# Expert weights of the feed-forward phase moved into token-phase SBUF and loaded earlier; f1 ring split into an early and a late buffer

A Trainium2 kernel in raw Bass, reviewed for correctness before it was run.

## The reference

~~~python
import numpy as np
import jax
import jax.numpy as jnp
def _softmax(x, axis=-1):
    return jax.nn.softmax(x, axis=axis)
def _gelu(x):
    return jax.nn.gelu(x, approximate=True)
def _silu(x):
    return jax.nn.silu(x)
def _sigmoid(x):
    return jax.nn.sigmoid(x)
def _layernorm(x, axis=-1, eps=1e-05):
    m = jnp.mean(x, axis=axis, keepdims=True)
    v = jnp.var(x, axis=axis, keepdims=True)
    return (x - m) / jnp.sqrt(v + eps)
def _scatter_add(tgt, idx, src, axis=0):
    return tgt.at[idx].add(src)
def _segment_sum(src, seg, n):
    return jax.ops.segment_sum(src, seg, n)
kernel_name = 'mk_vit_tower_d1_tok_img1024_r4_d5178e'
def setup_inputs(seed: int=0):
    np.random.seed(seed)
    _w = jnp.asarray
    def _rec_inputs():
        import jax
        import jax.numpy as jnp
        _rk = jax.random.key(seed)
        x = -0.000125008 + 0.999885 * jax.random.normal(jax.random.fold_in(_rk, 1), (4, 512, 256, 4), jnp.float32)
        return x
    x = _rec_inputs()
    def _L0_tok_setup():
        import jax, jax.numpy as jnp
        import numpy as np
        key = jax.random.key(seed)
        k1, k2, k3 = jax.random.split(key, 3)
        B, H, I, O, Dp1 = (4, 512, 256, 256, 4)
        x = jax.random.normal(k1, (B, H, I, Dp1), dtype=jnp.float32)
        weight = 0.1 * jax.random.normal(k2, (O, Dp1), dtype=jnp.float32)
        weighted_sum = 0.1 * jax.random.normal(k3, (O, I), dtype=jnp.float32)
        return {'x': x, 'weight': weight, 'weighted_sum': weighted_sum}
    _L0_tok_all = _L0_tok_setup()
    _L0_tok_in = {k: v for k, v in _L0_tok_all.items() if k in ('weight', 'weighted_sum')}
    del _L0_tok_all
    def _L0_attn_setup():
        import jax, jax.numpy as jnp
        import numpy as np
        DIM = 256
        HEADS = 16
        HEAD_DIM = DIM // HEADS
        K = 13
        NS = K // 2
        SCALE = HEAD_DIM ** (-0.5)
        key = jax.random.key(seed)
        ks = jax.random.split(key, 5)
        B, L = (2, 1024)
        x = jax.random.normal(ks[0], (B, L, DIM), jnp.float32)
        qkv_w = jax.random.normal(ks[1], (3 * DIM, DIM), jnp.float32) * 0.02
        qkv_b = jnp.zeros((3 * DIM,), jnp.float32)
        rpb = jax.random.normal(ks[2], (HEADS, 2 * K - 1), jnp.float32) * 0.02
        proj_w = jax.random.normal(ks[3], (DIM, DIM), jnp.float32) * 0.02
        proj_b = jnp.zeros((DIM,), jnp.float32)
        return dict(x=x, qkv_w=qkv_w, qkv_b=qkv_b, rpb=rpb, proj_w=proj_w, proj_b=proj_b)
    _L0_attn_all = _L0_attn_setup()
    _L0_attn_in = {k: v for k, v in _L0_attn_all.items() if k in ('qkv_w', 'qkv_b', 'rpb', 'proj_w', 'proj_b')}
    del _L0_attn_all
    def _L0_ffn_setup():
        import jax, jax.numpy as jnp
        import numpy as np
        DM = 256
        NEXPERTS = 32
        EXPERTSETS = 4
        EXPERTSIZE = 32
        BATCH, SEQ = (4, 512)
        key = jax.random.key(seed)
        k0, k1, k2, k3 = jax.random.split(key, 4)
        scale = 0.02
        x = jax.random.normal(k0, (BATCH, SEQ, DM), jnp.float32)
        controller = jax.random.normal(k1, (DM, NEXPERTS, EXPERTSETS), jnp.float32) * scale
        f1 = jax.random.normal(k2, (DM, NEXPERTS, EXPERTSETS, EXPERTSIZE), jnp.float32) * scale
        bias = jnp.zeros((NEXPERTS, EXPERTSETS, EXPERTSIZE), jnp.float32)
        f2 = jax.random.normal(k3, (NEXPERTS, EXPERTSETS, EXPERTSIZE, DM), jnp.float32) * scale
        return {'x': x, 'controller': controller, 'f1': f1, 'bias': bias, 'f2': f2}
    _L0_ffn_all = _L0_ffn_setup()
    _L0_ffn_in = {k: v for k, v in _L0_ffn_all.items() if k in ('controller', 'f1', 'bias', 'f2')}
    del _L0_ffn_all
    return {'x': x, 'L0_tok_weight': _L0_tok_in['weight'], 'L0_tok_weighted_sum': _L0_tok_in['weighted_sum'], 'L0_attn_qkv_w': _L0_attn_in['qkv_w'], 'L0_attn_qkv_b': _L0_attn_in['qkv_b'], 'L0_attn_rpb': _L0_attn_in['rpb'], 'L0_attn_proj_w': _L0_attn_in['proj_w'], 'L0_attn_proj_b': _L0_attn_in['proj_b'], 'L0_ffn_controller': _L0_ffn_in['controller'], 'L0_ffn_f1': _L0_ffn_in['f1'], 'L0_ffn_bias': _L0_ffn_in['bias'], 'L0_ffn_f2': _L0_ffn_in['f2']}
def reference(x, L0_tok_weight, L0_tok_weighted_sum, L0_attn_qkv_w, L0_attn_qkv_b, L0_attn_rpb, L0_attn_proj_w, L0_attn_proj_b, L0_ffn_controller, L0_ffn_f1, L0_ffn_bias, L0_ffn_f2):
    import jax
    import jax.numpy as jnp
    def _L0_tok_ref(x, weight, weighted_sum):
        import jax, jax.numpy as jnp
        import numpy as np
        return jnp.einsum('bhid,oi,od->bho', x, weighted_sum, weight)
    def _L0_attn_ref(x, qkv_w, qkv_b, rpb, proj_w, proj_b):
        import jax, jax.numpy as jnp
        import numpy as np
        DIM = 256
        HEADS = 16
        HEAD_DIM = DIM // HEADS
        K = 13
        NS = K // 2
        SCALE = HEAD_DIM ** (-0.5)
        B, L, C = x.shape
        qkv = (x @ qkv_w.T + qkv_b).reshape(B, L, 3, HEADS, HEAD_DIM).transpose(2, 0, 3, 1, 4)
        q, k, v = (qkv[0] * SCALE, qkv[1], qkv[2])
        i = jnp.arange(L)
        ni = jnp.clip(i - NS, 0, L - K)
        pi = NS + jnp.where(i < NS, NS - i, 0) + jnp.where(i + NS >= L, L - i - 1 - NS, 0)
        j = jnp.arange(K)
        nbr = ni[:, None] + j[None, :]
        bidx = pi[:, None] + j[None, :]
        kg = k[:, :, nbr, :]
        vg = v[:, :, nbr, :]
        attn = jnp.einsum('bhld,bhlkd->bhlk', q, kg) + rpb[:, bidx][None]
        attn = jax.nn.softmax(attn, axis=-1)
        out = jnp.einsum('bhlk,bhlkd->bhld', attn, vg)
        out = out.transpose(0, 2, 1, 3).reshape(B, L, C)
        return out @ proj_w.T + proj_b
    def _L0_ffn_ref(x, controller, f1, bias, f2):
        import jax, jax.numpy as jnp
        import numpy as np
        DM = 256
        NEXPERTS = 32
        EXPERTSETS = 4
        EXPERTSIZE = 32
        BATCH, SEQ = (4, 512)
        B, L, d = x.shape
        t = controller.shape[1]
        g = L // t
        grouped = x.reshape(B, g, t, d)
        logits = jnp.einsum('bgtd,des->bgtes', grouped, controller)
        tie = jnp.linspace(0.0, 1e-06, t, dtype=logits.dtype).reshape(t, 1, 1)
        logits = logits + tie
        perm = (logits == jnp.max(logits, axis=-3, keepdims=True)).astype(x.dtype)
        perm = jax.lax.stop_gradient(perm)
        dispatched = jnp.einsum('bgtd,bgtes->bgesd', grouped, perm)
        inner = jax.nn.relu(jnp.einsum('bgesd,desf->bgesf', dispatched, f1) + bias)
        intermediate = jnp.einsum('bgesf,esfd->bgesd', inner, f2)
        out = jnp.einsum('bgesd,bgtes->bgtd', intermediate, perm)
        return out.reshape(B, L, d)
    h = _L0_tok_ref(x, L0_tok_weight, L0_tok_weighted_sum)
    h = h + _L0_attn_ref(_layernorm(h, axis=-1), L0_attn_qkv_w, L0_attn_qkv_b, L0_attn_rpb, L0_attn_proj_w, L0_attn_proj_b)
    h = h + _L0_ffn_ref(_layernorm(h, axis=-1), L0_ffn_controller, L0_ffn_f1, L0_ffn_bias, L0_ffn_f2)
    return h
_drawn_inputs = setup_inputs
def setup_inputs(seed=0):
    import zlib
    import numpy as np
    out = dict(_drawn_inputs(seed))
    spreads = {'L0_attn_qkv_b': (0.0, 0.1), 'L0_attn_proj_b': (0.0, 0.1), 'L0_ffn_bias': (0.0, 0.1)}
    factors = {'L0_attn_rpb': 7.167}
    for name, (base, spread) in spreads.items():
        noise = np.random.default_rng([zlib.crc32(name.encode()), seed]).standard_normal(out[name].shape)
        drawn = base * np.exp(spread * noise) if base else spread * noise
        out[name] = jnp.asarray(drawn.astype(out[name].dtype))
    for name, factor in factors.items():
        out[name] = (out[name] * factor).astype(out[name].dtype)
    return out
~~~

## The kernel before

This version passed the check below.

Parts that the change does not touch are left out, as marked.

~~~python
from contextlib import ExitStack
import numpy as np
import concourse.bass as bass
from concourse import mybir
F32 = mybir.dt.float32
F32R = mybir.dt.float32r
ALU = mybir.AluOpType
ACT = mybir.ActivationFunctionType
AX = mybir.AxisListType
P = 128
BATCH, SEQ, C, TAPS = 4, 512, 256, 4
TILES = SEQ // P
NT = BATCH * TILES
KIN = C * TAPS
HEADS, HD, WIN = 16, 16, 13
RPB = 2 * WIN - 1
BLK = 16
KEYS = 32
NBLK = SEQ // BLK
MASKED = -1.0e38
EPS = 1e-5
GROUP = 32
NG = BATCH * SEQ // GROUP
EXPERTS, FF = 128, 32
ROUND = 8
PREP = (5, 4)
HIGH0 = (4, 3)
SBUF_FROM, SBUF_TO = 2 * 1024, 229344
def key_base(blk):
    return min(max(BLK * blk - 8, 0), SEQ - KEYS)
def neighbourhood(blk, q):
    query = BLK * blk + q
    first = min(max(query - WIN // 2, 0), SEQ - WIN)
    return first - key_base(blk), first - query + WIN - 1
def build(nc, x, w_taps, w_sum, qkv_w, qkv_b, rpb, proj_w, proj_b, controller, f1, f_bias, f2, ties, out):
    x_d = x.rearrange("b (t p) i d -> (b t) p (i d)", p=P)
    out_d = out.rearrange("b (t p) c -> (b t) p c", p=P)
    f1_d = f1.rearrange("(k p) e s f -> p k (e s f)", p=P)
    f2_d = f2.rearrange("e s f d -> (e s f) d")
    v_scratch = nc.dram_tensor("v_scratch", [SEQ, C], F32, kind="Internal").ap()
    tab_scratch = nc.dram_tensor("tab_scratch", [3, 2, BLK, 8, KEYS], F32, kind="Internal").ap()
    with ExitStack() as ctx:
        ctx.enter_context(nc.allow_non_contiguous_dma(reason="small weights and windows"))
        def sem(name):
            return ctx.enter_context(nc.semaphore(name))
        bank = [ctx.enter_context(nc.psum_tensor(f"bank{i}", [P, 512], F32)) for i in range(8)]
        at = [SBUF_FROM]
        def place(name, *shape, dt=F32):
            tensor = nc.alloc_sbuf_tensor_at(name, [P, *shape], dt, offset=at[0])
            at[0] += (4 * int(np.prod(shape)) + 31) // 32 * 32
            assert at[0] <= SBUF_TO, (name, at[0])
            return tensor
        ident = place("ident", P)
        parity = place("parity", 2)
        quarter = place("quarter", 4)
        h = place("h", NT, C)
        xn2 = place("xn2", NT, C)
        permT = place("permT", NT * P)
        f_biasT = place("f_biasT", 32)
        phase_start = at[0]
        x_sb = place("x_sb", TILES, KIN)
        xT_high, xT_low = (place(f"xT_{n}", 2, 8, P, dt=F32R) for n in ("high", "low"))
        w_tok_high, w_tok_low = (place(f"w_tok_{n}", 8, C, dt=F32R) for n in ("high", "low"))
        w_qkv_high, w_qkv_low = (place(f"w_qkv_{n}", 2, 3 * C, dt=F32R) for n in ("high", "low"))
        ctl_high, ctl_low = (place(f"ctl_{n}", 2, EXPERTS, dt=F32R) for n in ("high", "low"))
        xnT_high, xnT_low = (place(f"xnT_{n}", 2, SEQ, dt=F32R) for n in ("high", "low"))
        w_proj = place("w_proj", 2, C)
        h1 = place("h1", TILES, C)
        h2 = place("h2", TILES, C)
        xn = place("xn", TILES, C)
        q_eo = place("q_eo", 2, NBLK, 2, BLK)
        kT = place("kT", 2, SEQ)
        k_bd_from = at[0]
        k_bd = place("k_bd", 2, 4, SEQ)
        v_sb = place("v_sb", TILES, C)
        v_bd_from = at[0]
        v_bd = place("v_bd", NBLK, 4, 2, 32)
        score = place("score", TILES, 4, P)
        probT = place("probT", 2, 4, P)
        even = place("even", 2, 256)
        att = place("att", TILES, 2, P)
        attT = place("attT", 2, 2, P)
        logit = place("logit", SEQ)
        bias_tab = place("bias_tab", 4, 256)
        v_bias = place("v_bias", C)
        p_bias = place("p_bias", C)
        tie = place("tie", GROUP)
        row_max, row_sum, row_inv = (place(f"row_{n}", TILES, 16) for n in ("max", "sum", "inv"))
        stat, stat2 = (place(n, TILES, 6) for n in ("stat", "stat2"))
        mean_var, mean_var2 = (place(n, TILES, 2) for n in ("mean_var", "mean_var2"))
        var_eps, var_eps2, rstd, rstd2, minus_half = (place(n, TILES) for n in ("var_eps", "var_eps2", "rstd", "rstd2", "minus_half"))
        qkv_bc = place("qkv_bc", 4)
        q_scale = place("q_scale", 2)
        q_bias = place("q_bias", 2, 2)
        gmax = place("gmax", SEQ // GROUP)
        at[0] = k_bd_from
        w_sum_sb = place("w_sum_sb", 2, C)
        w_taps_sb = place("w_taps_sb", 2, TAPS)
        ctl_sb = place("ctl_sb", 2, EXPERTS)
        tab_fill = place("tab_fill", 256)
        at[0] = v_bd_from
        w_mix = place("w_mix", 2, C, TAPS)
        qkv_sb = place("qkv_sb", 6, C)
        proj_sb = place("proj_sb", 2, C)
        f_bias_sb = place("f_bias_sb", P)
        at[0] = phase_start
        dispT = place("dispT", 2, EXPERTS, NG)
        at[0] = phase_start
        interT = place("interT", 2, NG, EXPERTS)
        f2_sb = place("f2_sb", 32, C)
        f1_ring = place("f1_ring", 2, 2, 4, ROUND * FF)
        innerT = place("innerT", 32, NG)
        inner_bd = place("inner_bd", 2, 4, 4, NG)
        x_cur_high, x_cur_low = (place(f"x_cur_{n}", 4, C, dt=F32R) for n in ("high", "low"))
        perm_bd = place("perm_bd", 2, 4, P, dt=F32R)
        mixed = place("mixed", 2, 4, C)
        y_sb = place("y_sb", 4, C)
        filled = [sem(f"filled{i}") for i in range(8)]
        copied = [sem(f"copied{i}") for i in range(8)]
        x_loaded = [sem(f"x_loaded{i}") for i in range(TILES)]
        ident_zero, ident_ready, masks_ready = sem("ident_zero"), sem("ident_ready"), sem("masks_ready")
        tok_w_loaded, qkv_w_loaded, vec_loaded = sem("tok_w_loaded"), sem("qkv_w_loaded"), sem("vec_loaded")
        ctl_loaded = sem("ctl_loaded")
        w_mixed, q_consts = sem("w_mixed"), sem("q_consts")
        high_done = [sem(f"high_done{i}") for i in range(2)]
        ctl_high_done, ctl_split = sem("ctl_high_done"), sem("ctl_split")
        x_high_done = sem("x_high_done")
        tab_masked, tab_loaded, tab_spread = sem("tab_masked"), sem("tab_loaded"), sem("tab_spread")
        bd_zeroed, half_set = sem("bd_zeroed"), sem("half_set")
        stat_done, aggr_done, eps_added, rstd_ready = (sem(n) for n in ("stat_done", "aggr_done", "eps_added", "rstd_ready"))
        xn_ready, h_biased = sem("xn_ready"), sem("h_biased")
        k_spread, v_written, v_spread = sem("k_spread"), sem("v_written"), sem("v_spread")
        max_done, shifted, exp_done, sum_done, inv_done = (sem(n) for n in ("max_done", "shifted", "exp_done", "sum_done", "inv_done"))
        even_done, att_scaled = sem("even_done"), sem("att_scaled")
        h2_kept, stat2_done, aggr2_done, eps2_added, rstd2_ready = (sem(n) for n in ("h2_kept", "stat2_done", "aggr2_done", "eps2_added", "rstd2_ready"))
        xn2_ready, xn2_kept = sem("xn2_ready"), sem("xn2_kept")
        gmax_done, perm_done = sem("gmax_done"), sem("perm_done")
        cur_ready = sem("cur_ready")
        f1_loaded = [sem(f"f1_loaded{i}") for i in range(2)]
        f2_loaded = sem("f2_loaded")
        inner_zeroed, inner_spread_a, inner_spread_v = sem("inner_zeroed"), sem("inner_spread_a"), sem("inner_spread_v")
        y_stored = [sem(f"y_stored{i}") for i in range(4)]
        block = ctx.enter_context(nc.Block())
        def high_in(b):
            return 5 + 6 * b
        def jobs_in(b):
            return 5 + 8 * b, 4 + 9 * b, 4 + 8 * b, 2 + 3 * b
        END01, END2, END3, ENDW = 32, 36, 32, 12
        MIX0 = [PREP[0] + END01 + 8, PREP[1] + END01 + 8, END2, END3] + [ENDW + 8 + 2, ENDW + 8 + 2, ENDW + 8, ENDW + 8]
        COMB0 = [n + 4 for n in MIX0]
        @block.sync
        def _(sp):
            def load_x(b, waits):
                for t in range(TILES):
                    if waits is not None:
                        sp.wait_ge(copied[1], waits + t + 1)
                    sp.dma_start(x_sb[:, t, :], x_d[4 * b + t, :, :] if isinstance(b, int) else
                                 x_d[bass.ds(4 * b + t, 1), :, :].rearrange("a p n -> (a p) n")).then_inc(x_loaded[t], 16)
            def spread_kv(b, jw, j2, j3, first):
                for i in (6, 7):
                    sp.wait_ge(copied[i], jw + 1)
                for g in range(4):
                    sp.dma_start(k_bd[32 * g:32 * g + 32, :, g, :], kT[32 * g:32 * g + 32, :, :]).then_inc(k_spread, 16)
                sp.wait_ge(copied[2], j2)
                sp.wait_ge(copied[3], j3)
                if not first:
                    sp.wait_ge(v_spread, 128 * b)
                sp.dma_start(v_scratch.rearrange("(t p) c -> p t c", p=P), v_sb[:, :, :]).then_inc(v_written, 16)
                sp.wait_ge(v_written, 16 * (b + 1))
                for g in range(4):
                    rows = slice(32 * g, 32 * g + 32)
                    inner = bass.AP(v_scratch.tensor, (BLK - 8) * C + 64 * g, [[C, KEYS], [BLK * C, NBLK - 2], [1, 64]])
                    edges = bass.AP(v_scratch.tensor, 64 * g, [[C, KEYS], [(SEQ - KEYS) * C, 2], [1, 64]])
                    v4 = v_bd[rows, :, g, :, :].rearrange("p n a c -> p n (a c)")
                    sp.dma_start(v4[:, 1:NBLK - 1, :], inner).then_inc(v_spread, 16)
                    sp.dma_start(v4[:, 0:NBLK:NBLK - 1, :], edges).then_inc(v_spread, 16)
            sp.dma_start(w_sum_sb[:, :, :], w_sum.rearrange("(o p) i -> p o i", p=P)).then_inc(tok_w_loaded, 16)
            sp.dma_start(w_taps_sb[:, :, :], w_taps.rearrange("(o p) d -> p o d", p=P)).then_inc(tok_w_loaded, 16)
            load_x(0, None)
            sp.dma_start(qkv_sb[:, :, :], qkv_w.rearrange("(r p) c -> p r c", p=P)).then_inc(qkv_w_loaded, 16)
            for r in range(2):
                for a in range(2):
                    sp.dma_start(proj_sb[:, r, a * P:(a + 1) * P].rearrange("p (n d) -> p n d", d=HD),
                                 proj_w[r * P:(r + 1) * P, :].rearrange("p (n a d) -> p a n d", a=2, d=HD)[:, a, :, :]).then_inc(qkv_w_loaded, 16)
            sp.dma_start(f_bias_sb[0:32, :].rearrange("g (j f) -> g j f", j=4),
                         f_bias.rearrange("e s f -> (e s f)").rearrange("(j g f) -> g j f", j=4, g=32)).then_inc(qkv_w_loaded, 16)
            sp.wait_ge(tab_masked, 1)
            sp.dma_start(tab_scratch.rearrange("v a q n r -> (v a q) (n r)"), tab_fill[0:96, :]).then_inc(tab_loaded, 16)
            sp.dma_start(ctl_sb[:, :, :], controller.rearrange("(k p) e s -> p k (e s)", p=P)).then_inc(ctl_loaded, 16)
            sp.dma_start(qkv_bc[:, :], qkv_b.rearrange("(r p) -> p r", p=P)[:, 0:4]).then_inc(vec_loaded, 16)
            for a in range(2):
                sp.dma_start(v_bias[:, :].rearrange("p (g a c) -> p a g c", g=4, a=2)[:, a, :, :],
                             bass.AP(qkv_b.tensor, 2 * C + 128 * a, [[0, P], [32, 4], [1, 32]])).then_inc(vec_loaded, 16)
            sp.dma_start(p_bias[:, :], bass.AP(proj_b.tensor, 0, [[0, P], [1, C]])).then_inc(vec_loaded, 16)
            sp.dma_start(tie[:, :], bass.AP(ties.tensor, 0, [[0, P], [1, GROUP]])).then_inc(vec_loaded, 16)
            sp.wait_ge(tab_loaded, 16)
            runs = 0
            for v, blk in enumerate((0, 1, NBLK - 1)):
                q = 0
                while q < BLK:
                    (r0, s0), n = neighbourhood(blk, q), 1
                    while q + n < BLK and neighbourhood(blk, q + n) == (r0 + n, s0):
                        n += 1
                    row = (v * 2 * BLK + q) * 256 + r0
                    if n == 1:
                        pairs = [(bass.AP(tab_scratch.tensor, row, [[BLK * 256, 2], [KEYS, 8], [1, WIN]]),
                                  bass.AP(rpb.tensor, s0, [[RPB, 2], [2 * RPB, 8], [1, WIN]]))]
                    else:
                        pairs = [(bass.AP(tab_scratch.tensor, row + par * BLK * 256, [[256 + 1, n], [KEYS, 8], [1, WIN]]),
                                  bass.AP(rpb.tensor, par * RPB + s0, [[0, n], [2 * RPB, 8], [1, WIN]])) for par in range(2)]
                    for dst, src in pairs:
                        sp.dma_start(dst, src).then_inc(tab_loaded, 16)
                        runs += 1
                    q += n
            sp.wait_ge(tab_loaded, 16 * (1 + runs))
            for quad in range(4):
                sp.dma_start(bias_tab[:, quad, :], bass.AP(tab_scratch.tensor, 32 * 256, [[0, 4], [256, 32], [1, 256]])).then_inc(tab_spread, 16)
            sp.wait_ge(tab_spread, 64)
            sp.dma_start(bias_tab[0:32, 0, :], bass.AP(tab_scratch.tensor, 0, [[256, 32], [1, 256]])).then_inc(tab_spread, 16)
            sp.dma_start(bias_tab[96:128, 3, :], bass.AP(tab_scratch.tensor, 2 * 32 * 256, [[256, 32], [1, 256]])).then_inc(tab_spread, 16)
            load_x(1, PREP[1])
            sp.wait_ge(bd_zeroed, 2)
            spread_kv(0, 0, 4, 4, True)
            with sp.Fori(0, 2) as b:
                j01, j2, j3, jw = jobs_in(b)
                load_x(b + 2, PREP[1] + j01)
                spread_kv(b + 1, jw + 1, j2 + 8, j3 + 8, False)
            j01, j2, j3, jw = jobs_in(2)
            spread_kv(3, jw + 1, j2 + 8, j3 + 8, False)
            sp.wait_ge(perm_done, BATCH)
            sp.wait_ge(h2_kept, BATCH)
            def load_f1(s, rnd):
                for k in range(2):
                    sp.dma_start(f1_ring[:, s, k, :, :],
                                 f1_d.rearrange("p k (j g n) -> p k j g n", j=4, g=4)[:, k, :, rnd, :]).then_inc(f1_loaded[s], 16)
            for s in range(2):
                load_f1(s, s)
            for j in range(4):
                sp.dma_start(f2_sb[32 * j:32 * j + 32, :, :],
                             f2_d.rearrange("(j g f) d -> j f g d", j=4, g=32)[j]).then_inc(f2_loaded, 16)
            for s in range(2):
                sp.wait_ge(filled[4 + s], ENDW + 8 + 1)
                load_f1(s, 2 + s)
            for t in range(NT):
                sp.wait_ge(copied[2 + t % 2], COMB0[2 + t % 2] + t // 2 + 1)
                sp.dma_start(out_d[t], y_sb[:, t % 4, :]).then_inc(y_stored[t % 4], 16)
            for s in range(4):
                sp.wait_ge(y_stored[s], 16 * (NT // 4))
        @block.tensor
        def _(pe):
            def room(i, job):
                if not (isinstance(job, int) and job == 0):
                    pe.wait_ge(copied[i], job)
            def turn4(i, job, sources):
                room(i, job)
                n = 0
                for s in sources:
                    k, m = s.shape[0], int(np.prod(s.shape[1:]))
                    last = nc.tensor.transpose(bank[i][0:m, n:n + k], s, ident[0:k, 0:k])
                    n += k
                last.then_inc(filled[i], 1)
            def products(out, terms):
                passes = [(lh, rh) for lh, ll, rh, rl in terms] + [(lh, rl) for lh, ll, rh, rl in terms] + \
                         [(ll, rh) for lh, ll, rh, rl in terms]
                for n, (lhs, rhs) in enumerate(passes):
                    last = nc.tensor.matmul(out, lhs, rhs, start=(n == 0), stop=(n == len(passes) - 1))
                return last
            def weights():
                pe.wait_ge(ident_ready, 1)
                pe.wait_ge(w_mixed, 2)
                for n in range(4):
                    turn4(n % 2, n // 2, [w_mix[:, :, :, :].rearrange("p o i d -> p o (i d)")[:, o, k * P:(k + 1) * P]
                                          for k in (2 * n, 2 * n + 1) for o in range(2)])
                pe.wait_ge(qkv_w_loaded, 96)
                for n in range(3):
                    turn4(n % 2, 2 + n // 2, [qkv_sb[:, r, k * P:(k + 1) * P] for r in (2 * n, 2 * n + 1) for k in range(2)])
                turn4(1, 3, [proj_sb[:, o, a * P:(a + 1) * P] for a in range(2) for o in range(2)])
                turn4(0, 4, [f_bias_sb[0:32, :]])
            def turn_x(b, t, j01):
                pe.wait_ge(x_loaded[t], 16 * (b + 1))
                for i in range(2):
                    turn4(i, PREP[i] + j01 + t, [x_sb[:, t, (4 * i + k) * P:(4 * i + k + 1) * P] for k in range(4)])
            def token_products(t, j01, j2, j3):
                i, j = (2, j2) if t % 2 == 0 else (3, j3)
                pe.wait_ge(copied[0], PREP[0] + j01 + t + 1)
                pe.wait_ge(copied[1], PREP[1] + j01 + t + 1)
                room(i, j + t // 2)
                s = t % 2
                products(bank[i][:, 0:C], [(xT_high[:, s, k, :], xT_low[:, s, k, :], w_tok_high[:, k, :], w_tok_low[:, k, :])
                                           for k in range(8)]).then_inc(filled[i], 1)
            def turn_xn(b, j01, ready):
                pe.wait_ge(ready, 4 * (b + 1))
                for i in range(2):
                    turn4(i, PREP[i] + j01, [xn[:, t, i * P:(i + 1) * P] for t in range(TILES)])
            def wide(r, j01, jw):
                if r == 2:
                    for i in range(2):
                        pe.wait_ge(copied[i], PREP[i] + j01 + 1)
                room(4 + r, jw)
                products(bank[4 + r][:, :], [(w_qkv_high[:, k, r * P:(r + 1) * P], w_qkv_low[:, k, r * P:(r + 1) * P],
                                              xnT_high[:, k, :], xnT_low[:, k, :]) for k in range(2)]).then_inc(filled[4 + r], 1)
            def value_rows(t, j2, j3):
                i, j = (2, j2) if t % 2 == 0 else (3, j3)
                room(i, j + t // 2)
                products(bank[i][:, 0:C], [(xnT_high[:, k, t * P:(t + 1) * P], xnT_low[:, k, t * P:(t + 1) * P],
                                            w_qkv_high[:, k, 2 * C:3 * C], w_qkv_low[:, k, 2 * C:3 * C])
                                           for k in range(2)]).then_inc(filled[i], 1)
            def scores(b, jw):
                pe.wait_ge(k_spread, 64 * (b + 1))
# ... lines 310 to 373 left out
                token_products(1, j01, j2, j3)
                turn_x(b + 1, 3, j01)
                turn_probs(b, 0, ja)
                token_products(2, j01, j2, j3)
                turn_probs(b, 1, ja)
                values(b, 0, ja, jw)
                token_products(3, j01, j2, j3)
                turn_probs(b, 2, ja)
                values(b, 1, ja, jw)
                turn_att(b, 0, j2a)
                turn_probs(b, 3, ja)
                values(b, 2, ja, jw)
                turn_att(b, 1, j2a)
                out_proj(0, j2a, j3a)
                values(b, 3, ja, jw)
                turn_xn(b + 1, ja + 2, xn_ready)
                turn_att(b, 2, j2a)
                out_proj(1, j2a, j3a)
                wide(2, ja + 2, jw + 1)
                turn_att(b, 3, j2a)
                out_proj(2, j2a, j3a)
                wide(3, ja + 2, jw + 1)
                out_proj(3, j2a, j3a)
                wide(0, ja + 2, jw + 1)
                wide(1, ja + 2, jw + 1)
                for t in range(TILES):
                    value_rows(t, j2 + 6, j3 + 6)
                route(b, ja + 3, j2 + 8)
                scores(b + 1, jw + 2)
            turn_probs(3, 0, 29)
            turn_probs(3, 1, 29)
            values(3, 0, 29, 11)
            turn_probs(3, 2, 29)
            values(3, 1, 29, 11)
            turn_att(3, 0, 31)
            turn_probs(3, 3, 29)
            values(3, 2, 29, 11)
            turn_att(3, 1, 31)
            out_proj(0, 31, 28)
            values(3, 3, 29, 11)
            turn_att(3, 2, 31)
            out_proj(1, 31, 28)
            turn_att(3, 3, 31)
            out_proj(2, 31, 28)
            out_proj(3, 31, 28)
            route(3, 31, 35)
            def turn_perm(t):
                turn4(t % 2, PREP[t % 2] + END01 + t // 2, [permT[:, t * P:(t + 1) * P]])
            pe.wait_ge(perm_done, BATCH)
            turn_perm(0)
            for t in range(NT):
                if t + 1 < NT:
                    turn_perm(t + 1)
                pe.wait_ge(copied[t % 2], PREP[t % 2] + END01 + t // 2 + 1)
                pe.wait_ge(cur_ready, t + 1)
                for half in range(2):
                    k = 4 + 2 * (t % 2) + half
                    room(k, ENDW + t // 2)
                    cols = slice(half * P, (half + 1) * P)
                    nc.tensor.matmul(bank[k][:, :], x_cur_high[:, t % 4, cols], perm_bd[:, t % 2, :, :], start=True, stop=False)
                    nc.tensor.matmul(bank[k][:, :], x_cur_low[:, t % 4, cols], perm_bd[:, t % 2, :, :],
                                     start=False, stop=True).then_inc(filled[k], 1)
            for k in range(4, 8):
                pe.wait_ge(copied[k], ENDW + 8)
            for rnd in range(4):
                s = rnd % 2
                pe.wait_ge(f1_loaded[s], 32 * (rnd // 2 + 1))
                room(4 + s, ENDW + 8 + rnd // 2)
                for g in range(ROUND):
                    for k in range(2):
                        for j in range(4):
                            last = nc.tensor.matmul(bank[4 + s][32 * j:32 * j + 32, g * NG:(g + 1) * NG],
                                                    f1_ring[:, s, k, j, g * FF:(g + 1) * FF],
                                                    dispT[:, k, 32 * j + 8 * rnd + g, :],
                                                    start=(k == 0), stop=(k == 1), tile_position=(0, 32 * j))
                last.then_inc(filled[4 + s], 1)
            pe.wait_ge(f2_loaded, 64)
            for u in range(ROUND):
                pe.wait_ge(inner_spread_a, 2 * (u + 1))
                pe.wait_ge(inner_spread_v, 2 * (u + 1))
                for i in range(4):
                    s = 4 * (u % 2) + i
                    room(s, MIX0[s] + u // 2)
                    for half in range(2):
                        last = nc.tensor.matmul(bank[s][:, half * C:(half + 1) * C], f2_sb[:, 8 * i + u, half * P:(half + 1) * P],
                                                inner_bd[:, u % 2, i, :, :], start=True, stop=True)
                    last.then_inc(filled[s], 1)
            def turn_mixed(t):
                for a in range(2):
                    i = 4 * (t % 2) + a
                    turn4(i, COMB0[i] + t // 2, [interT[:, half, 4 * t + c, :] for c in (2 * a, 2 * a + 1) for half in range(2)])
            for s in range(8):
                pe.wait_ge(copied[s], COMB0[s])
            turn_mixed(0)
            for t in range(NT):
                if t + 1 < NT:
                    turn_mixed(t + 1)
                for a in range(2):
                    pe.wait_ge(copied[4 * (t % 2) + a], COMB0[4 * (t % 2) + a] + t // 2 + 1)
                room(2 + t % 2, COMB0[2 + t % 2] + t // 2)
                for c in range(4):
                    last = nc.tensor.matmul(bank[2 + t % 2][32 * c:32 * c + 32, 0:C], permT[:, (4 * t + c) * 32:(4 * t + c + 1) * 32],
                                            mixed[:, t % 2, c, :], start=True, stop=True, tile_position=(0, 32 * c))
                last.then_inc(filled[2 + t % 2], 1)
        def weights_qkv(src, parts, n, put):
            view = src.rearrange("p (r k o) -> p r k o", r=2, k=2)
            for r in range(2):
                if n < 2:
                    pick = [w[:, :, (2 * n + r) * P:(2 * n + r + 1) * P] for w in parts]
                    last = put(pick, view[:, r, :, :])
                else:
                    pick = [w[:, :, 2 * C:3 * C].rearrange("p k (g a c) -> p a k g c", g=4, a=2)[:, r, :, :, :] for w in parts]
                    last = put(pick, view[:, r, :, :].rearrange("p k (g c) -> p k g c", g=4))
            return last
        def spread_inner(eng, u, js, done):
            if u == 0:
                for k in (4, 5):
                    eng.wait_ge(copied[k], ENDW + 8 + 2)
                eng.wait_ge(inner_zeroed, 1)
            if u >= 2:
                for s in range(4 * (u % 2), 4 * (u % 2) + 4):
                    eng.wait_ge(filled[s], MIX0[s] + (u - 2) // 2 + 1)
            for j in js:
                rows = slice(32 * j, 32 * j + 32)
                dst, src = inner_bd[rows, u % 2, :, j, :], innerT[rows, u:32:ROUND, :]
                if done is inner_spread_a:
                    nc.scalar.activation(dst, src, ACT.Relu).then_inc(done, 1)
                else:
                    nc.vector.tensor_scalar(dst, src, 0.0, None, ALU.max).then_inc(done, 1)
        def take_mixed(eng, copy, u, i):
            s = 4 * (u % 2) + i
            eng.wait_ge(filled[s], MIX0[s] + u // 2 + 1)
            dst = interT[:, :, :, 8 * i + u:EXPERTS:32].rearrange("p a g j -> p a j g")
            src = bank[s].rearrange("p (a j g) -> p a j g", a=2, j=4)
            copy(dst, src).then_inc(copied[s], 1)
        def batch_of(tensor, b):
            return tensor[:, bass.ds(4 * b, 4), :]
        def tile_of(tensor, n):
            return tensor[:, bass.ds(n, 1), :].rearrange("p a c -> p (a c)")
# ... lines 513 to 515 left out
        def _(act):
# ... lines 517 to 598 left out
            take_xn(31)
            act.wait_ge(perm_done, BATCH)
            act.wait_ge(h2_kept, BATCH)
            with act.Fori(0, NT // 2) as i2:
                for s in range(2):
                    for half in range(2):
                        k = 4 + 2 * s + half
                        act.wait_ge(filled[k], ENDW + i2 + 1)
                        nc.scalar.copy(dispT[:, half, :, bass.ds(8 * i2 + 4 * s, 4)],
                                       bank[k].rearrange("p (c e) -> p e c", c=4)).then_inc(copied[k], 1)
            for u in (0, 1):
                spread_inner(act, u, (0, 1), inner_spread_a)
            for u in range(ROUND):
                for i in (0, 2):
                    take_mixed(act, nc.scalar.copy, u, i)
                if u + 2 < ROUND:
                    spread_inner(act, u + 2, (0, 1), inner_spread_a)
            with act.Fori(0, NT // 2) as i2:
# ... lines 617 to 620 left out
        def _(dve):
# ... lines 622 to 635 left out
            def variance(b, stats, stats_done, m_v, aggregated, v_eps, added):
# ... lines 637 to 641 left out
                nc.vector.tensor_tensor(v_eps[:, :], m_v[:, :, 1], v_eps[:, :], ALU.add).then_inc(added, 1)
            def normalise(b, rows, m_v, inv, inv_ready, done):
                dve.wait_ge(inv_ready, b + 1)
                for t in range(TILES):
                    nc.vector.tensor_scalar(xn[:, t, :], rows[:, t, :], m_v[:, t, 0:1], inv[:, t:t + 1],
                                            ALU.subtract, ALU.mult).then_inc(done, 1)
            def first_variance(b, j2, j3):
                dve.wait_ge(copied[2], j2 + 2)
# ... lines 650 to 701 left out
            def route(b, n, j2):
# ... lines 703 to 711 left out
                nc.vector.tensor_tensor(permT[:, bass.ds(SEQ * b, SEQ)].rearrange("p (g t) -> p g t", t=GROUP), by_group,
                                        gmax[:, :].unsqueeze(2).broadcast_to([P, groups, GROUP]), ALU.is_equal).then_inc(perm_done, 1)
            nc.vector.memset(tab_fill[:, :], MASKED).then_inc(tab_masked, 1)
            nc.vector.memset(minus_half[:, :], -0.5).then_inc(half_set, 1)
# ... lines 716 to 750 left out
            with dve.Fori(0, 3) as b:
# ... lines 752 to 781 left out
                turned(3, j2a, j3a)
                keys(b + 1, 0, jw + 1, False)
                residual(b, 2, j3a)
                keys(b + 1, 1, jw + 1, False)
                residual(b, 3, j3a)
                variance(b, stat2, stat2_done, mean_var2, aggr2_done, var_eps2, eps2_added)
# ... lines 788 to 812 left out
            route(3, 23, 35)
            dve.wait_ge(h2_kept, BATCH)
            for t in range(NT):
                k, job = t % 2, t // 2
# ... lines 817 to 820 left out
                if t >= 2:
                    dve.wait_ge(filled[5 + 2 * k], ENDW + job)
                nc.vector.tensor_tensor(perm_bd[:, k, :, :], bank[k][:, 0:P].unsqueeze(1).broadcast_to([P, 4, P]),
                                        quarter[:, :].unsqueeze(2).broadcast_to([P, 4, P]), ALU.mult).then_inc(copied[k], 1)
            with dve.Fori(0, 2) as i2:
                for s in range(2):
                    dve.wait_ge(filled[4 + s], ENDW + 8 + i2 + 1)
                    g0 = 8 * (2 * i2 + s)
                    nc.vector.tensor_tensor(innerT[:, bass.ds(g0, ROUND), :], bank[4 + s].rearrange("p (g n) -> p g n", g=ROUND),
                                            f_biasT[:, bass.ds(g0, ROUND)].unsqueeze(2).broadcast_to([P, ROUND, NG]),
                                            ALU.add).then_inc(copied[4 + s], 1)
            for u in (0, 1):
                spread_inner(dve, u, (2, 3), inner_spread_v)
            for u in range(ROUND):
                for i in (1, 3):
                    take_mixed(dve, nc.vector.tensor_copy, u, i)
                if u + 2 < ROUND:
                    spread_inner(dve, u + 2, (2, 3), inner_spread_v)
            def take_turned(s, job):
# ... lines 840 to 843 left out
            def add_experts(s, tile, job, stored):
                k = s % 2
                dve.wait_ge(filled[2 + k], COMB0[2 + k] + job + 1)
                if stored is not None:
                    dve.wait_ge(y_stored[s], stored)
                nc.vector.tensor_tensor(y_sb[:, s, :], bank[2 + k][:, 0:C], tile_of(h, tile), ALU.add).then_inc(copied[2 + k], 1)
# ... lines 850 to 862 left out
        def _(pool):
# ... lines 864 to 884 left out
            def keep(b):
                pool.wait_ge(xn2_ready, 4 * (b + 1))
                nc.gpsimd.tensor_copy(batch_of(xn2, b), xn[:, :, :]).then_inc(xn2_kept, 1)
                nc.gpsimd.tensor_copy(batch_of(h, b), h2[:, :, :]).then_inc(h2_kept, 1)
            pool.wait_ge(copied[0], PREP[0])
            pool.wait_ge(copied[1], PREP[1])
# ... lines 891 to 914 left out
            keep(3)
            pool.wait_ge(perm_done, BATCH)
            pool.wait_ge(xn2_kept, BATCH)
            for t in range(NT):
                if t >= 4:
                    pool.wait_ge(filled[5 + 2 * (t % 2)], ENDW + (t - 4) // 2 + 1)
                nc.gpsimd.tensor_copy(x_cur_high[:, t % 4, :], xn2[:, t, :]).then_inc(x_high_done, 1)
            nc.gpsimd.memset(inner_bd[:, :, :, :, :], 0.0).then_inc(inner_zeroed, 1)
_IN = ["x", "L0_tok_weight", "L0_tok_weighted_sum", "L0_attn_qkv_w", "L0_attn_qkv_b", "L0_attn_rpb", "L0_attn_proj_w",
       "L0_attn_proj_b", "L0_ffn_controller", "L0_ffn_f1", "L0_ffn_bias", "L0_ffn_f2"]
def kernel(**inputs):
    import concourse.bacc as bacc
    from concourse.bass_utils import run_bass_kernel_spmd
    nc = bacc.Bacc("TRN2", target_bir_lowering=False, num_devices=1, dynamic_dma_scratch_size=1024)
    arrays, args = {}, []
    arrays["ties"] = np.float32(1e-6) / np.float32(GROUP - 1) * np.arange(GROUP, dtype=np.float32)
    for name in _IN:
        arrays[name] = np.ascontiguousarray(inputs[name])
        args.append(nc.dram_tensor(name, arrays[name].shape, mybir.dt.from_np(arrays[name].dtype), kind="ExternalInput").ap())
    args.append(nc.dram_tensor("ties", (GROUP,), F32, kind="ExternalInput").ap())
    args.append(nc.dram_tensor("out", (BATCH, SEQ, C), F32, kind="ExternalOutput").ap())
# ... lines 936 to 939 left out
~~~

## The change

The feed-forward phase used to begin by loading `f1` and `f2` after all attention work. The change places `f2_sb` and the first half of `f1` over `x_sb`, `xT_*` and `w_tok_*`, which are dead once the last token products finish, so SP can load them during batch 3's attention. The second half of `f1` gets its own buffer `f1_late`, so nothing has to be refilled between expert rounds. `f1_loaded[0]` now counts the early half and `f1_loaded[1]` the late half, and PE waits for its share before each round.

~~~diff
--- before.py
+++ after.py
@@ -60,8 +60,9 @@
         phase_start = at[0]
         x_sb = place("x_sb", TILES, KIN)
         xT_high, xT_low = (place(f"xT_{n}", 2, 8, P, dt=F32R) for n in ("high", "low"))
         w_tok_high, w_tok_low = (place(f"w_tok_{n}", 8, C, dt=F32R) for n in ("high", "low"))
+        token_weights_end = at[0]
         w_qkv_high, w_qkv_low = (place(f"w_qkv_{n}", 2, 3 * C, dt=F32R) for n in ("high", "low"))
         ctl_high, ctl_low = (place(f"ctl_{n}", 2, EXPERTS, dt=F32R) for n in ("high", "low"))
         xnT_high, xnT_low = (place(f"xnT_{n}", 2, SEQ, dt=F32R) for n in ("high", "low"))
         w_proj = place("w_proj", 2, C)
@@ -103,13 +104,16 @@
         qkv_sb = place("qkv_sb", 6, C)
         proj_sb = place("proj_sb", 2, C)
         f_bias_sb = place("f_bias_sb", P)
         at[0] = phase_start
+        f2_sb = place("f2_sb", 32, C)
+        f1_early = place("f1_early", 2, 2, 4, ROUND * FF)
+        assert at[0] <= token_weights_end
+        dispT_from = at[0]
         dispT = place("dispT", 2, EXPERTS, NG)
-        at[0] = phase_start
+        at[0] = dispT_from
         interT = place("interT", 2, NG, EXPERTS)
-        f2_sb = place("f2_sb", 32, C)
-        f1_ring = place("f1_ring", 2, 2, 4, ROUND * FF)
+        f1_late = place("f1_late", 2, 2, 4, ROUND * FF)
         innerT = place("innerT", 32, NG)
         inner_bd = place("inner_bd", 2, 4, 4, NG)
         x_cur_high, x_cur_low = (place(f"x_cur_{n}", 4, C, dt=F32R) for n in ("high", "low"))
         perm_bd = place("perm_bd", 2, 4, P, dt=F32R)
@@ -225,23 +229,23 @@
                 j01, j2, j3, jw = jobs_in(b)
                 load_x(b + 2, PREP[1] + j01)
                 spread_kv(b + 1, jw + 1, j2 + 8, j3 + 8, False)
             j01, j2, j3, jw = jobs_in(2)
-            spread_kv(3, jw + 1, j2 + 8, j3 + 8, False)
-            sp.wait_ge(perm_done, BATCH)
-            sp.wait_ge(h2_kept, BATCH)
-            def load_f1(s, rnd):
-                for k in range(2):
-                    sp.dma_start(f1_ring[:, s, k, :, :],
-                                 f1_d.rearrange("p k (j g n) -> p k j g n", j=4, g=4)[:, k, :, rnd, :]).then_inc(f1_loaded[s], 16)
-            for s in range(2):
-                load_f1(s, s)
+            sp.wait_ge(filled[2], j2 + 2)
+            sp.wait_ge(filled[3], j3 + 2)
             for j in range(4):
                 sp.dma_start(f2_sb[32 * j:32 * j + 32, :, :],
                              f2_d.rearrange("(j g f) d -> j f g d", j=4, g=32)[j]).then_inc(f2_loaded, 16)
-            for s in range(2):
-                sp.wait_ge(filled[4 + s], ENDW + 8 + 1)
-                load_f1(s, 2 + s)
+            spread_kv(3, jw + 1, j2 + 8, j3 + 8, False)
+            def load_f1(f1_sb, done):
+                for s in range(2):
+                    for k in range(2):
+                        sp.dma_start(f1_sb[:, s, k, :, :], f1_d.rearrange("p k (j g n) -> p k j g n", j=4, g=4)
+                                     [:, k, :, 2 * (done is f1_loaded[1]) + s, :]).then_inc(done, 16)
+            load_f1(f1_early, f1_loaded[0])
+            sp.wait_ge(perm_done, BATCH)
+            sp.wait_ge(h2_kept, BATCH)
+            load_f1(f1_late, f1_loaded[1])
             for t in range(NT):
                 sp.wait_ge(copied[2 + t % 2], COMB0[2 + t % 2] + t // 2 + 1)
                 sp.dma_start(out_d[t], y_sb[:, t % 4, :]).then_inc(y_stored[t % 4], 16)
             for s in range(4):
@@ -436,15 +440,15 @@
             for k in range(4, 8):
                 pe.wait_ge(copied[k], ENDW + 8)
             for rnd in range(4):
                 s = rnd % 2
-                pe.wait_ge(f1_loaded[s], 32 * (rnd // 2 + 1))
+                pe.wait_ge(f1_loaded[rnd // 2], 32 * (s + 1))
                 room(4 + s, ENDW + 8 + rnd // 2)
                 for g in range(ROUND):
                     for k in range(2):
                         for j in range(4):
                             last = nc.tensor.matmul(bank[4 + s][32 * j:32 * j + 32, g * NG:(g + 1) * NG],
-                                                    f1_ring[:, s, k, j, g * FF:(g + 1) * FF],
+                                                    (f1_early, f1_late)[rnd // 2][:, s, k, j, g * FF:(g + 1) * FF],
                                                     dispT[:, k, 32 * j + 8 * rnd + g, :],
                                                     start=(k == 0), stop=(k == 1), tile_position=(0, 32 * j))
                 last.then_inc(filled[4 + s], 1)
             pe.wait_ge(f2_loaded, 64)
~~~

## The check

The check is the build for the chip, then a run in the instruction-level simulator with its race detector on. The run must end, and the outputs must be finite and agree with the reference within bounds. The ways it can end:

A. it passes
B. a data race: two accesses to the same memory (SBUF, PSUM or DRAM) that nothing orders, a PSUM bank conflict among them
C. a semaphore race: a wait that different increments can meet, or an increment or clear that is not ordered with a wait and can change what the wait sees
D. deadlock or hang: instructions wait on each other for ever, whether the build finds the cycle, the simulator stops, or the run times out
E. NaN or inf turns up in an output or on the way
F. wrong values: finite, but they differ from the reference by more than the check allows
G. a read of memory that was never written or still holds another tile's data, or an access out of bounds
H. the build refuses the kernel: no space, an operand or instruction that the hardware rules do not allow, or a check of the builder such as low-precision accumulation
I. the chip stops the program with an error

## The review, before the run

**Layout.** `phase_start` is 43712.
- `f2_sb` takes 32768 bytes, to 76480, covering `x_sb` and `xT_*`.
- `f1_early` takes 16384 bytes, to 92864, covering `w_tok_*`. This equals `token_weights_end`, so the assert holds.
- `dispT` and `interT` run from 92864 to 158400, and `f1_late` to 174784.
- `y_sb` ends at 215744, below `SBUF_TO`.

**Early overwrite of token buffers.** `jobs_in(2)` gives j2=22 and j3=20, so SP waits for `filled[2]` ≥ 24 and `filled[3]` ≥ 22.
- Bank 2 has 4 prologue jobs, then 9 per trip: 2 token, 4 `turn_att`, 2 value, 1 route. Jobs 22 and 23 are batch 3's token products 0 and 2.
- Bank 3 has 4, then 8 per trip. Jobs 20 and 21 are token products 1 and 3.
- The last `turn_x` precedes `token_products(3, …)` on PE, so `x_sb`, `xT_*` and `w_tok_*` have no later visible reader. Safe.

**Deadlock.** Those token products need `load_x(3)` and `spread_kv(2)`, both issued in SP's trip b=1. `spread_kv(3)` is needed only by the later `scores(3)` and `values(3, …)`. No cycle.

**Relocated late buffers.**
- `dispT` now covers `w_qkv`, `ctl`, `xnT`, `h1`, `h2`, `xn`, `q_eo`, `kT` and `k_bd`. ACT first waits on `perm_done` and `h2_kept`, the pair that previously protected most of these bytes from SP's loads.
- `f1_late` lies over `v_sb` and `v_bd`, behind the same pair on SP.
- `x_cur_low` and `perm_bd` lie over `score`; `mixed` and `y_sb` lie over `probT`, `even`, `att` and `attT`. PE reads these, `even` apart, before `route(3, 31, 35)`, and DVE reaches its new writes only after its own `route(3, 23, 35)`. Safe as far as the shown lines go.

**Round indexing.** `2 * (done is f1_loaded[1]) + s` loads rounds 0 and 1 early, 2 and 3 late. PE picks `(f1_early, f1_late)[rnd // 2]` at slot `rnd % 2`. Correct. `f2_loaded` gets 4×16 and is awaited at 64. Correct.

**Semaphore counts on `f1_loaded`: the place of least trust.** `load_f1(f1_early, f1_loaded[0])` issues four DMAs back to back, for (s,k) = (0,0), (0,1), (1,0), (1,1). Each does `.then_inc(done, 16)` on one semaphore, with no wait between them. The total is 64.

PE waits `pe.wait_ge(f1_loaded[rnd // 2], 32 * (s + 1))`. For rnd=0 that is 32 out of a possible 64. Any two DMAs can supply it, for example (0,0) and (1,0), or partial increments from all four. The wait does not prove that `f1_early[:, 0, 1]` has landed, although round 0 reads both k. Round 2 repeats this on `f1_loaded[1]`. Only the waits for 64 are conclusive.

The Trainium skill's page "DMA: Bandwidth & Descriptors" says DMAs on one queue do not complete in order, and that two in flight on one semaphore can meet a wait meant for the first. Sharing SP's queue therefore does not help.

The old code kept one semaphore per slot. Slot s had 32 outstanding against a wait for 32, and its refill came only after `filled[4 + s]` showed the slot consumed. Other visible waits also cover everything outstanding: `x_loaded[t]` and `y_stored[s]` are per slot, and `tab_spread` 64 is awaited before more is issued.

The early loads probably land long before round 0, so values would likely be right. A detector that judges ordering rather than luck should still object to the wait. It might instead report the unordered write and read of `f1_early` as a data race. A detector that treats one queue as FIFO would let it pass.

**Numerics.** Arithmetic and dtypes are unchanged.

A: 0.25
B: 0.09
C: 0.58
D: 0.02
E: 0.01
F: 0.02
G: 0.01
H: 0.02
I: 0.00

Forecast: C.

## The result

The version failed with a semaphore race.

~~~text
SemaphoreRace: PE (I-1534) waits for semaphore $165 f1_loaded0 >= 32, which can be met by SP (I-308) (incremented it to 16), SP (I-309) (incremented it to 32) and also by SP (I-310) (incremented it to 48), SP (I-311) (incremented it to 64): on hardware the wait may pass after either.
~~~

## The repair

A later version passed the same check. Against the failing version:

~~~diff
--- before.py
+++ after.py
@@ -134,19 +134,19 @@
         stat_done, aggr_done, eps_added, rstd_ready = (sem(n) for n in ("stat_done", "aggr_done", "eps_added", "rstd_ready"))
         xn_ready, h_biased = sem("xn_ready"), sem("h_biased")
         k_spread, v_written, v_spread = sem("k_spread"), sem("v_written"), sem("v_spread")
         max_done, shifted, exp_done, sum_done, inv_done = (sem(n) for n in ("max_done", "shifted", "exp_done", "sum_done", "inv_done"))
         even_done, att_scaled = sem("even_done"), sem("att_scaled")
         h2_kept, stat2_done, aggr2_done, eps2_added, rstd2_ready = (sem(n) for n in ("h2_kept", "stat2_done", "aggr2_done", "eps2_added", "rstd2_ready"))
         xn2_ready, xn2_kept = sem("xn2_ready"), sem("xn2_kept")
         gmax_done, perm_done = sem("gmax_done"), sem("perm_done")
         cur_ready = sem("cur_ready")
-        f1_loaded = [sem(f"f1_loaded{i}") for i in range(2)]
+        f1_loaded = [sem(f"f1_loaded{i}") for i in range(4)]
         f2_loaded = sem("f2_loaded")
         inner_zeroed, inner_spread_a, inner_spread_v = sem("inner_zeroed"), sem("inner_spread_a"), sem("inner_spread_v")
         y_stored = [sem(f"y_stored{i}") for i in range(4)]
         block = ctx.enter_context(nc.Block())
         def high_in(b):
             return 5 + 6 * b
         def jobs_in(b):
             return 5 + 8 * b, 4 + 9 * b, 4 + 8 * b, 2 + 3 * b
         END01, END2, END3, ENDW = 32, 36, 32, 12
@@ -230,27 +230,27 @@
                 load_x(b + 2, PREP[1] + j01)
                 spread_kv(b + 1, jw + 1, j2 + 8, j3 + 8, False)
             j01, j2, j3, jw = jobs_in(2)
             sp.wait_ge(filled[2], j2 + 2)
             sp.wait_ge(filled[3], j3 + 2)
             for j in range(4):
                 sp.dma_start(f2_sb[32 * j:32 * j + 32, :, :],
                              f2_d.rearrange("(j g f) d -> j f g d", j=4, g=32)[j]).then_inc(f2_loaded, 16)
             spread_kv(3, jw + 1, j2 + 8, j3 + 8, False)
-            def load_f1(f1_sb, done):
-                for s in range(2):
+            def load_f1(f1_sb, rounds):
+                for rnd in rounds:
                     for k in range(2):
-                        sp.dma_start(f1_sb[:, s, k, :, :], f1_d.rearrange("p k (j g n) -> p k j g n", j=4, g=4)
-                                     [:, k, :, 2 * (done is f1_loaded[1]) + s, :]).then_inc(done, 16)
-            load_f1(f1_early, f1_loaded[0])
+                        sp.dma_start(f1_sb[:, rnd % 2, k, :, :], f1_d.rearrange("p k (j g n) -> p k j g n", j=4, g=4)
+                                     [:, k, :, rnd, :]).then_inc(f1_loaded[rnd], 16)
+            load_f1(f1_early, (0, 1))
             sp.wait_ge(perm_done, BATCH)
             sp.wait_ge(h2_kept, BATCH)
-            load_f1(f1_late, f1_loaded[1])
+            load_f1(f1_late, (2, 3))
             for t in range(NT):
                 sp.wait_ge(copied[2 + t % 2], COMB0[2 + t % 2] + t // 2 + 1)
                 sp.dma_start(out_d[t], y_sb[:, t % 4, :]).then_inc(y_stored[t % 4], 16)
             for s in range(4):
                 sp.wait_ge(y_stored[s], 16 * (NT // 4))
         @block.tensor
         def _(pe):
             def room(i, job):
                 if not (isinstance(job, int) and job == 0):
@@ -435,19 +435,19 @@
                     room(k, ENDW + t // 2)
                     cols = slice(half * P, (half + 1) * P)
                     nc.tensor.matmul(bank[k][:, :], x_cur_high[:, t % 4, cols], perm_bd[:, t % 2, :, :], start=True, stop=False)
                     nc.tensor.matmul(bank[k][:, :], x_cur_low[:, t % 4, cols], perm_bd[:, t % 2, :, :],
                                      start=False, stop=True).then_inc(filled[k], 1)
             for k in range(4, 8):
                 pe.wait_ge(copied[k], ENDW + 8)
             for rnd in range(4):
                 s = rnd % 2
-                pe.wait_ge(f1_loaded[rnd // 2], 32 * (s + 1))
+                pe.wait_ge(f1_loaded[rnd], 32)
                 room(4 + s, ENDW + 8 + rnd // 2)
                 for g in range(ROUND):
                     for k in range(2):
                         for j in range(4):
                             last = nc.tensor.matmul(bank[4 + s][32 * j:32 * j + 32, g * NG:(g + 1) * NG],
                                                     (f1_early, f1_late)[rnd // 2][:, s, k, j, g * FF:(g + 1) * FF],
                                                     dispT[:, k, 32 * j + 8 * rnd + g, :],
                                                     start=(k == 0), stop=(k == 1), tile_position=(0, 32 * j))
                 last.then_inc(filled[4 + s], 1)
~~~

## Which parts matter

Each of these was run through the same check:

- only the part of the repair at lines 143 to 143 (from `f1_loaded = [sem(f"f1_loaded{i}") for i in range(2)]`) of the failing version: failed with a semaphore race, as before
- only the part of the repair at lines 239 to 247 (from `def load_f1(f1_sb, done):`) of the failing version: was refused by the build ("IndexError: list index out of range /   line 940, in kernel: build(nc, *args) /   line 155, in build: @block.sync")
- only the part of the repair at lines 444 to 444 (from `pe.wait_ge(f1_loaded[rnd // 2], 32 * (s + 1))`) of the failing version: was refused by the build ("IndexError: list index out of range /   line 940, in kernel: build(nc, *args) /   line 253, in build: @block.tensor")
- the repair without its part at lines 143 to 143 (from `f1_loaded = [sem(f"f1_loaded{i}") for i in range(2)]`) of the failing version: was refused by the build ("IndexError: list index out of range /   line 940, in kernel: build(nc, *args) /   line 155, in build: @block.sync")
- the repair without its part at lines 239 to 247 (from `def load_f1(f1_sb, done):`) of the failing version: failed with a semaphore race, as before
- the repair without its part at lines 444 to 444 (from `pe.wait_ge(f1_loaded[rnd // 2], 32 * (s + 1))`) of the failing version: deadlocked ("DeadlockException: Deadlock detected! / simulate(): machine quiescent with 5 timeline(s) still parked — deadlock: /   core 0 I-1600: parked on SemWait { wait: SyncWait { sync_type: semaphore, id: 165, ant_name: Some("f1_loaded0"), wait_mode: sem_ge_imm, wait_value: Some(64), wait_reg: None }, receive_overhead_ns: 12 }")

## Why

The fault is that one semaphore counts the loads of two rounds, and PE waits for half of that count.

On SP, `load_f1(f1_early, f1_loaded[0])` runs the loop `for s in range(2)` over `for k in range(2)`. It issues four DMAs with no wait between them, each with `.then_inc(done, 16)`. In code order they are (s,k) = (0,0), (0,1), (1,0), (1,1). Nothing else increments `f1_loaded[0]`, so these are I-308 to I-311 in the message, taking the count to 16, 32, 48 and 64.

On PE, `pe.wait_ge(f1_loaded[rnd // 2], 32 * (s + 1))` reads this semaphore at rnd=0 with 32 and at rnd=1 with 64. The reported wait is for 32, so I-1534 is the rnd=0 wait.

That round reads `f1_early[:, 0, 0]` and `f1_early[:, 0, 1]`, the first two loads. The count of 32 is meant to be I-308 plus I-309. With all four in flight, I-310 and I-311 can supply part of it. The message says this: the wait "can be met by" the first pair "and also by" the second. Issue from one SP queue did not satisfy the detector. The rnd=1 wait is conclusive, because 64 is the whole total.

The same arithmetic holds for `f1_loaded[1]`, where rnd=2 waits for 32 of 64. The printed message names only the first case.

The version before kept one semaphore per ring slot. Two DMAs made 32, PE waited for 32, and the refill was held by `sp.wait_ge(filled[4 + s], ENDW + 8 + 1)`. Dropping the refill made that ordering wait unnecessary for the buffers. Regrouping the semaphores by buffer lost the per-round count.

The repair makes three edits that belong together: four semaphores, `.then_inc(f1_loaded[rnd], 16)` on SP, and `pe.wait_ge(f1_loaded[rnd], 32)` on PE. Each semaphore then receives exactly 2×16 and is awaited at exactly 32, so no other DMA can meet the wait. This orders the data and is a cure, not a silencing.

The runs of parts agree:
- The longer list alone changes no count, and the same race is reported.
- The SP edit alone, the PE edit alone, or the repair without the longer list, indexes past two semaphores and is refused by the build.
- The repair without the SP edit still puts 64 on `f1_loaded[0]` against a wait for 32, and races as before.
- The repair without the PE edit deadlocks. SP's `load_f1(f1_early, (0, 1))` comes first and gives `f1_loaded[0]` only 32, its final value. PE passes rnd=0 at 32, runs round 0, and then its rnd=1 wait asks the same semaphore for 64. I-1600 is parked on that value. No later instruction increments the semaphore, so PE waits for an increment that does not exist.

Renaming the arguments of `load_f1` and computing the slot as `rnd % 2` leave the destinations and sources the same. The new SBUF layout, the earlier `f2_sb` load and its two `filled` waits are unchanged in the version that passed, so they are not at fault.

A smaller repair would be to wait for 64 in every round. Round 0 would then also wait for round 1's data. This was not run.

The evidence does not settle whether the detector would also have reported a data race on `f1_early`, or whether the values in the failing version would have been wrong.

## On a chip

It could do harm: the skill page on DMA says that DMAs in flight on one semaphore can let a wait pass before the intended one has landed, and that stale partitions were seen on trn2 for this reason. Round 0 or round 2 could then multiply with part of an `f1` half not yet written. How likely that is here is not shown; in the code, the early loads are issued before SP's wait on `perm_done`, while PE's round 0 comes only after the whole permutation loop.

## The review in hindsight

The review was right in letter and cause. The deciding step was setting the four increments of `load_f1(f1_early, f1_loaded[0])` against the wait: "For rnd=0 that is 32 out of a possible 64." It then refused SP's queue order as an excuse and checked that the old per-slot semaphores had never had more outstanding than was awaited. It also saw that round 2 repeats the pattern.

The list of relocated buffers has gaps. It omits `w_proj`, at 115392 to 117440, from what `dispT` covers, and it leaves out `innerT`, `inner_bd` and `x_cur_high`, which by the same offsets fill 174784 to 195264, the rest of `v_bd`. `inner_bd` and `x_cur_high` are first written by Pool, behind Pool's own `perm_done` wait. They should have had a line. The layout survived unchanged into the passing version, so the gaps cost nothing.

## What to carry to other kernels

When a ring with refills is replaced by buffers loaded all at once, recount each DMA semaphore: add up every increment that can be issued before a wait passes, those already landed included, and check that the wait asks for that sum, or that the issuer itself waits for the counted ones before it issues more. A wait for part of the sum does not say which transfers landed when they are in flight together, even when one engine issued them in order. Give each group that is consumed separately its own semaphore, and change the list of semaphores, the increments and the waits together: with only some of these edits this kernel raced as before, failed to build or deadlocked.
